# A change to a kernel

A Trainium2 kernel in Tile for eight cores. Each change is traced through the code before it is run; then its result is given, and at the end why.

## The inputs

From the reference program:

~~~python
kernel_name = 'mk_xattn_seq_d2_seqx_r2_ea539b'
~~~

The reference program's inputs, by name, type and shape, before any split over the cores:

~~~text
x: bfloat16 [4, 1024, 512]
ctx_768: bfloat16 [4, 1024, 384]
L0_xattn_Wq: bfloat16 [512, 1024]
L0_xattn_Wk: bfloat16 [384, 1024]
L0_xattn_Wv: bfloat16 [384, 1024]
L0_xattn_Wo: bfloat16 [1024, 512]
L0_xattn_bo: bfloat16 [512]
L0_xattn_gamma: bfloat16 [512]
L0_xattn_beta: bfloat16 [512]
L1_xattn_norm_w: bfloat16 [512]
L1_xattn_wq: bfloat16 [512, 512]
L1_xattn_wkv: bfloat16 [384, 1024]
L1_xattn_wout: bfloat16 [512, 512]
~~~

## The kernel

This version passes the check below.

~~~python
import ml_dtypes
import numpy as np
from collections import deque
from contextlib import ExitStack
from concourse import bass, mybir
from concourse.libnrt import PhysicalAddress, logical_to_physical_core_id
from concourse.kernels.custom_comms.operand import get_peer_info
F32 = mybir.dt.float32
BF = mybir.dt.bfloat16
ALU = mybir.AluOpType
ACTF = mybir.ActivationFunctionType
AX = mybir.AxisListType
ET = mybir.EngineType
P = 128
SHIFT = 30.0
RMIN, RMAX = 1e-36, 1e30
GROUPS = [list(range(8))]
def input_shard_spec():
    return {
        "x": (("core_a", "core_b"), "hbm", None),
        "ctx_768": (("core_a", "core_b"), "hbm", None),
    }
def _rope_tables():
    inv_freq = 1.0 / 10000.0 ** (np.arange(0, 32, 2, dtype=np.float32) / 32)
    t = np.arange(1024, dtype=np.float32)
    fr = np.einsum("i,j->ij", t, inv_freq).astype(np.float32)
    c, s = np.cos(fr), np.sin(fr)
    return np.ascontiguousarray(np.concatenate([c, c, -s, s], axis=-1).astype(ml_dtypes.bfloat16))
def _phys(arm, rank):
    base = arm.logical - arm.logical % 8
    phys = logical_to_physical_core_id(base + rank, arm.node_id_4)
    return PhysicalAddress.from_phys(phys, node_id=arm.node_id_4)
def _peer(arm, sender, rank):
    return get_peer_info(sender, _phys(arm, rank))
def kernel(tc, ins, outs):
    nc = tc.nc
    out = outs[0]
    pid = nc.sync.partition_id()
    half = pid % 2
    x_d = ins["x"].rearrange("a t d -> (a t) d")
    ctx_d = ins["ctx_768"].rearrange("a t d -> (a t) d")
    rope = nc.inline_tensor(_rope_tables(), name="rope_tab")
    ident_d = nc.inline_tensor(np.eye(128).astype(ml_dtypes.bfloat16), name="ident_tab")
    with ExitStack() as es:
        sb = es.enter_context(tc.tile_pool(name="sb", bufs=1))
        wk2 = es.enter_context(tc.tile_pool(name="wk2", bufs=2))
        pP = es.enter_context(tc.tile_pool(name="pP", bufs=6))
        psS = es.enter_context(tc.psum_pool(name="psS", bufs=3))
        psA = es.enter_context(tc.psum_pool(name="psA", bufs=1))
        psM = es.enter_context(tc.psum_pool(name="psM", bufs=1))
        mhalf = sb.tile([P, 16], F32, name="mhalf")
        nc.gpsimd.memset(mhalf[:], -0.5)
        ident = sb.tile([P, P], BF, name="ident")
        gb = sb.tile([P, 8], F32, name="gb")
        gam, bet = gb[:, 0:4], gb[:, 4:8]
        nw = sb.tile([P, 4], F32, name="nw")
        bo = sb.tile([P, 512], BF, name="bo")
        x_sb = sb.tile([P, 4, 512], BF, name="x_sb")
        ctx_sb = sb.tile([P, 4, 384], BF, name="ctx_sb")
        wk_sb = sb.tile([P, 3, 1024], BF, name="wk_sb")
        wq_sb = sb.tile([P, 4, 1024], BF, name="wq_sb", tag="wq")
        wv_sb = sb.tile([P, 3, 1024], BF, name="wv_sb")
        wo_sb = sb.tile([P, 8, 512], BF, name="wo_sb")
        w1q_sb = sb.tile([P, 4, 512], BF, name="w1q_sb")
        w1kv_sb = sb.tile([P, 3, 1024], BF, name="w1kv_sb")
        w1o_sb = sb.tile([P, 4, 512], BF, name="w1o_sb")
        rtab = sb.tile([P, 4, 4, 16], BF, name="rtab")
        x_r = x_d[:, :].rearrange("(n p) d -> p n d", p=P)
        ctx_r = ctx_d[:, :].rearrange("(n p) d -> p n d", p=P)
        wk_r = ins["L0_xattn_Wk"].rearrange("(k p) n -> p k n", p=P)
        wq_r = ins["L0_xattn_Wq"].rearrange("(k p) n -> p k n", p=P)
        wv_r = ins["L0_xattn_Wv"].rearrange("(k p) n -> p k n", p=P)
        small = sb.tile([P, 12], BF, name="small")
        nc.sync.dma_start(x_sb[:, 0:2, :], x_r[:, 0:2, :])
        nc.scalar.dma_start(ident[:], ident_d[:, :])
        nc.scalar.dma_start(ctx_sb[:], ctx_r)
        with nc.allow_non_contiguous_dma(reason="small"):
            nc.sync.dma_start(small[:, 0:4], ins["L0_xattn_gamma"].rearrange("(k p) -> p k", p=P))
            nc.sync.dma_start(small[:, 4:8], ins["L0_xattn_beta"].rearrange("(k p) -> p k", p=P))
        nc.sync.dma_start(wk_sb[:, :, 0:256], wk_r[:, :, 0:256])
        nc.scalar.dma_start(wq_sb[:, :, 0:256], wq_r[:, :, 0:256])
        nc.sync.dma_start(wv_sb[:, :, 0:512], wv_r[:, :, 0:512])
        nc.sync.dma_start(wk_sb[:, :, 256:1024], wk_r[:, :, 256:1024])
        nc.sync.dma_start(wq_sb[:, :, 256:1024], wq_r[:, :, 256:1024])
        nc.sync.dma_start(x_sb[:, 2:4, :], x_r[:, 2:4, :])
        nc.sync.dma_start(wv_sb[:, :, 512:1024], wv_r[:, :, 512:1024])
        with nc.allow_non_contiguous_dma(reason="small"):
            nc.sync.dma_start(small[:, 8:12], ins["L1_xattn_norm_w"].rearrange("(k p) -> p k", p=P))
        nc.sync.dma_start(bo[:], ins["L0_xattn_bo"].rearrange("(o n) -> o n", o=1).broadcast_to([P, 512]))
        nc.sync.dma_start(rtab[:].rearrange("p n a b -> p n (a b)"),
                          rope[bass.ds(half * 512, 512), :].rearrange("(n p) c -> p n c", p=P))
        nc.sync.dma_start(w1kv_sb[:], ins["L1_xattn_wkv"].rearrange("(k p) n -> p k n", p=P))
        nc.sync.dma_start(wo_sb[:], ins["L0_xattn_Wo"].rearrange("(k p) n -> p k n", p=P))
        nc.sync.dma_start(w1q_sb[:], ins["L1_xattn_wq"].rearrange("(k p) n -> p k n", p=P))
        nc.sync.dma_start(w1o_sb[:], ins["L1_xattn_wout"].rearrange("(k p) n -> p k n", p=P))
        KN, VN = 4 * 512, 4 * 8 * 65
        ctxT = sb.tile([P, 3, 512], BF, name="ctxT")
        hT = sb.tile([P, 4, 512], BF, name="hT", tag="hT")
        KVo = [sb.tile([P, KN + VN], BF, name=f"KVo{g}") for g in range(2)]
        KVr = [sb.tile([P, KN + VN], BF, name=f"KVr{g}") for g in range(2)]
        QT = sb.tile([P, 8, 512], BF, name="QT")
        part = sb.tile([P, 8, 260], F32, name="part", tag="part")
        cur = {}
        def alloc_o():
            cur["O"] = sb.tile([P, 4, 1024], BF, name="O", tag="O")
            cur["OT"] = sb.tile([P, 8, 512], BF, name="OT", tag="OT")
        alloc_o()
        x1 = sb.tile([P, 4, 512], F32, name="x1")
        K1N, V1N = 4 * 512, 4 * 16 * 33
        KV1o = sb.tile([P, K1N + V1N], BF, name="KV1o")
        KV1r = sb.tile([P, K1N + V1N], BF, name="KV1r")
        Q1z = sb.tile([P, 4, 4, 2, 128], BF, name="Q1z")
        q1t = sb.tile([P, 4, 2, 512], BF, name="q1t")
        k1n = sb.tile([P, 4, 512], BF, name="k1n", tag="k1n")
        rec = sb.tile([P, 128], F32, name="rec")
        R0 = rec[:, 0:64].rearrange("p (h q) -> p h q", q=4)
        R1 = rec[:, 64:128].rearrange("p (q h) -> p q h", q=4)
        okm = sb.tile([P, 128], BF, name="okm")
        ok = sb.tile([P, 2], F32, name="ok")
        okb = sb.tile([P, 2], BF, name="okb")
        okall = sb.tile([P, 8, 2], BF, name="okall")
        okc = sb.tile([P, 1], BF, name="okc")
        ones = sb.tile([P, 1], BF, name="ones")
        nc.vector.memset(ones[:], 1.0)
        count = sb.tile([1, 1], mybir.dt.int32, name="count")
        def kt_ap(t, g, p4):
            return t[g][:, p4 * 512:(p4 + 1) * 512]
        def v_ap(t, g):
            return t[g][:, KN:KN + VN].rearrange("p (k h d) -> p k h d", k=4, d=65)
        def v1_ap(t):
            return t[:, K1N:K1N + V1N].rearrange("p (k h d) -> p k h d", k=4, d=33)
        for g in range(2):
            nc.vector.memset(v_ap(KVo, g)[:, :, :, 64:65], 1.0)
        nc.vector.memset(v1_ap(KV1o)[:, :, :, 32:33], 1.0)
        def ring(name, shape, dt):
            return psS.tile(shape, dt, name=name, tag="S")
        def mbank(name, shape, dt):
            return psM.tile(shape, dt, name=name, tag="M")
        def ecopy(eng, dst, src):
            if eng == "a":
                nc.scalar.copy(dst, src)
            else:
                nc.vector.tensor_copy(dst, src)
        st = sb.tile([P, 4, 6], F32, name="st")
        mv = sb.tile([P, 4, 2], F32, name="mv")
        rstd = sb.tile([P, 4], F32, name="rstd")
        xh = sb.tile([P, 4, 512], BF, name="xh", tag="xh")
        def layernorm(b):
            for n in (2 * b, 2 * b + 1):
                nc.vector.bn_stats(st[:, n, :], x_sb[:, n, :])
                nc.vector.bn_aggr(mv[:, n, :], st[:, n, :])
            sl = slice(2 * b, 2 * b + 2)
            nc.vector.tensor_scalar(rstd[:, sl], mv[:, sl, 1], 1e-5, None, ALU.add)
            nc.gpsimd.tensor_tensor(rstd[:, sl], rstd[:, sl], mhalf[:, 0:2], ALU.pow)
            for n in (2 * b, 2 * b + 1):
                nc.vector.tensor_scalar(xh[:, n, :], x_sb[:, n, :], mv[:, n, 0:1], rstd[:, n:n + 1],
                                        ALU.subtract, ALU.mult)
        man = tc.manual_schedule(engines={ET.PE, ET.Activation, ET.DVE, ET.Pool})
        man.__enter__()
        warm = sb.tile([P, 512], BF, name="warm", tag="raw0")
        nc.vector.memset(warm[:], 0.0)
        wps = ring("warm", [P, 512], F32)
        for _ in range(9):
            nc.tensor.matmul(wps[:], lhsT=warm[:, 0:P], rhs=warm[:], start=True, stop=True)
        layernorm(0)
        nc.gpsimd.tensor_copy(gb[:], small[:, 0:8])
        def t_ctx():
            pa = ring("tp", [P, 1024], BF)
            pb = ring("tp", [P, 512], BF)
            for k in range(3):
                for n in range(4):
                    t, c = (pa, k * 4 + n) if k < 2 else (pb, n)
                    nc.tensor.transpose(t[:, c * P:(c + 1) * P], ctx_sb[:, n, k * P:(k + 1) * P], ident[:])
            nc.scalar.copy(ctxT[:, 0:2, :].rearrange("p k c -> p (k c)"), pa[:])
            nc.scalar.copy(ctxT[:, 2, :], pb[:])
        def h_evac(b, k, src, e):
            o = hT[:, k, b * 256:(b + 1) * 256]
            if e == "a":
                nc.scalar.activation(o, src, ACTF.Identity, bias=bet[:, k:k + 1], scale=gam[:, k:k + 1])
            else:
                nc.vector.tensor_scalar(o, src, gam[:, k:k + 1], bet[:, k:k + 1], ALU.mult, ALU.add)
        def t_h0():
            ps = [ring("tp", [P, 512], BF) for _ in range(2)]
            for n in range(2):
                for k in range(4):
                    nc.tensor.transpose(ps[k % 2][:, (k // 2) * 256 + n * P:(k // 2) * 256 + (n + 1) * P],
                                        xh[:, n, k * P:(k + 1) * P], ident[:])
            for k in range(4):
                h_evac(0, k, ps[k % 2][:, (k // 2) * 256:(k // 2 + 1) * 256], "va"[k % 2])
        def t_h1():
            ps = mbank("tp", [P, 1024], BF)
            for k in range(4):
                for n in range(2):
                    nc.tensor.transpose(ps[:, (k * 2 + n) * P:(k * 2 + n + 1) * P],
                                        xh[:, 2 + n, k * P:(k + 1) * P], ident[:])
            for k in range(4):
                h_evac(1, k, ps[:, k * 256:(k + 1) * 256], "v")
            yield 0
        def q_proj(b, p0, np_, e, al=mbank):
            ps = al("qp", [P, np_, 256], F32)
            for i in range(np_):
                p = p0 + i
                for k in range(4):
                    nc.tensor.matmul(ps[:, i, :], lhsT=wq_sb[:, k, p * P:(p + 1) * P],
                                     rhs=hT[:, k, b * 256:(b + 1) * 256], start=(k == 0), stop=(k == 3))
                if i < np_ - 1:
                    yield 1
            ecopy(e, QT[:, p0:p0 + np_, b * 256:(b + 1) * 256], ps[:])
            yield 0
        def k_proj(p0, np_, e, al=mbank):
            ps = al("kp", [P, np_, 512], F32)
            for i in range(np_):
                p = p0 + i
                for k in range(3):
                    nc.tensor.matmul(ps[:, i, :], lhsT=wk_sb[:, k, p * P:(p + 1) * P],
                                     rhs=ctxT[:, k, :], start=(k == 0), stop=(k == 2))
                if i < np_ - 1:
                    yield 1
            o = (p0 % 4) * 512
            ecopy(e, KVo[p0 // 4][:, o:o + 512 * np_], ps[:].rearrange("p a c -> p (a c)"))
            yield 0
        def v_proj(kt0, g, e):
            ps = ring("vp", [P, 2, 512], F32)
            for i in range(2):
                kt = kt0 + i
                for k in range(3):
                    nc.tensor.matmul(ps[:, i, :], lhsT=ctxT[:, k, kt * P:(kt + 1) * P],
                                     rhs=wv_sb[:, k, g * 512:(g + 1) * 512], start=(k == 0), stop=(k == 2))
            ecopy(e, v_ap(KVo, g)[:, kt0:kt0 + 2, :, 0:64], ps[:].rearrange("p a (h d) -> p a h d", d=64))
            yield 0
        def ot_tr(b, g, al=mbank):
            ps = al("otp", [P, 4, 256], BF)
            for i in range(4):
                p = 4 * g + i
                for n in range(2):
                    nc.tensor.transpose(ps[:, i, n * P:(n + 1) * P], cur["O"][:, 2 * b + n, p * P:(p + 1) * P], ident[:])
            nc.vector.tensor_copy(cur["OT"][:, 4 * g:4 * g + 4, b * 256:(b + 1) * 256], ps[:])
            yield 0
        rst = sb.tile([P, 4, 6], F32, name="rst")
        rmv = sb.tile([P, 4, 2], F32, name="rmv")
        rr = sb.tile([P, 4], F32, name="rr")
        xn = sb.tile([P, 4, 512], BF, name="xn", tag="xh")
        xnT = sb.tile([P, 4, 512], BF, name="xnT")
        def wo_proj(q):
            ps = mbank("wo", [P, 512], F32)
            for p in range(8):
                nc.tensor.matmul(ps[:], lhsT=cur["OT"][:, p, q * P:(q + 1) * P], rhs=wo_sb[:, p, :],
                                 start=(p == 0), stop=(p == 7))
                if p % 2 and p < 7:
                    yield 1
            nc.vector.scalar_tensor_tensor(x1[:, q, :], ps[:], 0.125, x1[:, q, :], ALU.mult, ALU.add)
            def post():
                nc.vector.bn_stats(rst[:, q, :], x1[:, q, :])
                nc.vector.bn_aggr(rmv[:, q, :], rst[:, q, :])
                yield 1
                nc.vector.scalar_tensor_tensor(rr[:, q:q + 1], rmv[:, q, 0:1], rmv[:, q, 0:1], rmv[:, q, 1:2],
                                               ALU.mult, ALU.add)
                nc.vector.tensor_scalar(rr[:, q:q + 1], rr[:, q:q + 1], 1e-5, None, ALU.add)
                nc.gpsimd.tensor_tensor(rr[:, q:q + 1], rr[:, q:q + 1], mhalf[:, 0:1], ALU.pow)
                yield 2
                nc.vector.tensor_scalar(xn[:, q, :], x1[:, q, :], rr[:, q:q + 1], None, ALU.mult)
            vq.append([0, post(), ("xn", q)])
            yield 0
        def xn_tr(q, al=mbank):
            ps = al("tp", [P, 512], BF)
            for k in range(4):
                nc.tensor.transpose(ps[:, k * P:(k + 1) * P], xn[:, q, k * P:(k + 1) * P], ident[:])
            nc.vector.tensor_copy(xnT[:, :, q * P:(q + 1) * P], ps[:].rearrange("p (k c) -> p k c", k=4))
            yield 0
        done = set()
        vq = deque()
        def rope_norm(raw, tab, write, qscale):
            t1 = wk2.tile([P, 512], BF, name="t1", tag="t1")
            t2 = wk2.tile([P, 512], BF, name="t2", tag="t2")
            ss = wk2.tile([P, 16], F32, name="ss", tag="ss")
            rnb = wk2.tile([P, 16], BF, name="rnb", tag="rnb")
            r4 = raw[:].rearrange("p (h a d) -> p h a d", a=2, d=16)
            o4 = t2[:].rearrange("p (h a d) -> p h a d", a=2, d=16)
            cosb = tab[:, 0:2, :].rearrange("p a d -> p (a d)").unsqueeze(1).broadcast_to([P, 16, 32])
            nsb = tab[:, 2, :].unsqueeze(1).broadcast_to([P, 16, 16])
            psb = tab[:, 3, :].unsqueeze(1).broadcast_to([P, 16, 16])
            nc.vector.tensor_tensor(t1[:].rearrange("p (h d) -> p h d", d=32),
                                    raw[:].rearrange("p (h d) -> p h d", d=32), cosb, ALU.mult)
            nc.vector.tensor_tensor(o4[:, :, 0, :], r4[:, :, 1, :], nsb, ALU.mult)
            nc.vector.tensor_tensor(o4[:, :, 1, :], r4[:, :, 0, :], psb, ALU.mult)
            yield 1
            nc.vector.tensor_tensor(t1[:], t1[:], t2[:], ALU.add)
            nc.vector.tensor_tensor(t2[:], t1[:], t1[:], ALU.mult)
            yield 1
            nc.vector.tensor_reduce(ss[:], t2[:].rearrange("p (h d) -> p h d", d=32), AX.X, ALU.add)
            nc.vector.tensor_scalar(ss[:], ss[:], 1e-24, qscale, ALU.max, ALU.mult)
            nc.gpsimd.tensor_tensor(rnb[:], ss[:], mhalf[:], ALU.pow)
            yield 4
            write(t1, rnb)
        def k1_proj(kt, e):
            ps = ring("k1p", [P, 512], F32)
            for k in range(3):
                nc.tensor.matmul(ps[:], lhsT=ctxT[:, k, kt * P:(kt + 1) * P], rhs=w1kv_sb[:, k, 0:512],
                                 start=(k == 0), stop=(k == 2))
            def wr(t1, rnb):
                nc.vector.tensor_tensor(k1n[:, kt, :].rearrange("p (h d) -> p h d", d=32),
                                        t1[:].rearrange("p (h d) -> p h d", d=32),
                                        rnb[:].unsqueeze(2).broadcast_to([P, 16, 32]), ALU.mult)
            kv = wk2.tile([P, 512], BF, name="raw", tag="raw")
            ecopy(e, kv[:], ps[:])
            vq.append([0, rope_norm(kv, rtab[:, kt], wr, 1.0), ("k1", kt)])
            yield 0
        def v1_proj(kt, e):
            ps = mbank("v1p", [P, 512], F32)
            for k in range(3):
                nc.tensor.matmul(ps[:], lhsT=ctxT[:, k, kt * P:(kt + 1) * P], rhs=w1kv_sb[:, k, 512:1024],
                                 start=(k == 0), stop=(k == 2))
            ecopy(e, v1_ap(KV1o)[:, kt, :, 0:32], ps[:].rearrange("p (h d) -> p h d", d=32))
            yield 0
        def k1_tr(kt):
            ps = mbank("k1t", [P, 4, P], BF)
            for t in range(4):
                nc.tensor.transpose(ps[:, t, :], k1n[:, kt, t * P:(t + 1) * P], ident[:])
            nc.vector.tensor_copy(KV1o[:, 0:K1N].rearrange("p (t c) -> p t c", t=4)[:, :, kt * P:(kt + 1) * P], ps[:])
            yield 0
        def q1_proj(q):
            ps = mbank("q1p", [P, 512], F32)
            for k in range(4):
                nc.tensor.matmul(ps[:], lhsT=xnT[:, k, q * P:(q + 1) * P], rhs=w1q_sb[:, k, :],
                                 start=(k == 0), stop=(k == 3))
                if k == 1:
                    yield 1
            def wr(t1, rnb):
                for par in range(2):
                    nc.vector.tensor_tensor(
                        q1t[:, q, par, :].rearrange("p (h a d) -> p h a d", a=2, d=32)[:, :, par, :],
                        t1[:].rearrange("p (h a d) -> p h a d", a=2, d=32)[:, :, par, :],
                        rnb[:].rearrange("p (h a) -> p h a", a=2)[:, :, par].unsqueeze(2).broadcast_to([P, 8, 32]),
                        ALU.mult)
            raw = wk2.tile([P, 512], BF, name="raw", tag="raw")
            nc.vector.tensor_copy(raw[:], ps[:])
            vq.append([0, rope_norm(raw, rtab[:, q], wr, 1.0 / 32.0), ("q1", q)])
            yield 0
        def q1_tr(q, al=mbank):
            ps = al("q1tp", [P, 1024], BF)
            for i in range(8):
                t, par = i // 2, i % 2
                nc.tensor.transpose(ps[:, i * P:(i + 1) * P], q1t[:, q, par, t * P:(t + 1) * P], ident[:])
            nc.vector.tensor_copy(Q1z[:, q].rearrange("p t a c -> p (t a c)"), ps[:])
            yield 0
        O1 = sb.tile([P, 4, 512], BF, name="O1", tag="k1n")
        O1T = sb.tile([P, 4, 512], BF, name="O1T")
        yb = sb.tile([P, 4, 512], BF, name="yb")
        evs = {}
        def o1_tr(q, al=mbank):
            ps = al("o1t", [P, 512], BF)
            for k in range(4):
                nc.tensor.transpose(ps[:, k * P:(k + 1) * P], O1[:, q, k * P:(k + 1) * P], ident[:])
            nc.vector.tensor_copy(O1T[:, :, q * P:(q + 1) * P], ps[:].rearrange("p (k c) -> p k c", k=4))
            yield 0
        def w1o_proj(q):
            ps = mbank("w1o", [P, 512], F32)
            for k in range(4):
                nc.tensor.matmul(ps[:], lhsT=O1T[:, k, q * P:(q + 1) * P], rhs=w1o_sb[:, k, :],
                                 start=(k == 0), stop=(k == 3))
                if k == 1:
                    yield 1
            nc.vector.tensor_tensor(yb[:, q, :], ps[:], x1[:, q, :], ALU.add)
            yield 0
        def check(c, i):
            nc.vector.tensor_scalar(okm[:, c], rec[:, c], RMIN, None, ALU.is_ge)
            nc.vector.scalar_tensor_tensor(okm[:, c], rec[:, c], RMAX, okm[:, c], ALU.is_le, ALU.mult)
            nc.vector.tensor_reduce(ok[:, i:i + 1], okm[:, c], AX.X, ALU.min)
        def share_flags():
            nc.vector.tensor_tensor(okb[:], ok[:, 0:1].broadcast_to([P, 2]), ok[:, 1:2].broadcast_to([P, 2]), ALU.min)
            with tc.collective(replica_groups=GROUPS, shared_outs=[okall[:]], sems=1, stream="flags") as cc:
                inc = cc.remote_dma_broadcast_einops(okall[:], okb[:], remote_sem=cc.sems[0], repeat="R p f -> S p R f")
                cc.wait_inc(cc.sems[0], inc, acquire=[okall[:]])
        def count_flags():
            nc.vector.tensor_reduce(okc[:], okall[:].rearrange("p r f -> p (r f)"), AX.X, ALU.min)
            ps = psA.tile([1, 1], F32, name="cnt", tag="acc")
            nc.tensor.matmul(ps[:], lhsT=okc[:], rhs=ones[:], start=True, stop=True)
            nc.vector.tensor_copy(count[:], ps[:])
        last = {}
        def last_part(u, tr):
            for k in (2 * u, 2 * u + 1):
                nc.tensor.transpose(tr[:, (k % 2) * P:(k % 2 + 1) * P], O1[:, 3, k * P:(k + 1) * P], ident[:])
            nc.vector.tensor_copy(O1T[:, 2 * u:2 * u + 2, 384:512], tr[:].rearrange("p (k c) -> p k c", k=2))
        def last_mm(u, c):
            for k in (2 * u, 2 * u + 1):
                nc.tensor.matmul(last["ps"][:, c], lhsT=O1T[:, k, 384:512], rhs=w1o_sb[:, k, c],
                                 start=(u == 0 and k == 0 and c.start == 0), stop=(k == 3), skip_group_check=True)
        halves = slice(0, 256), slice(256, 512)
        def last_head():
            last_part(0, ring("o1t", [P, 256], BF))
            last["ps"] = mbank("w1o", [P, 512], F32)
            last_mm(0, slice(0, 512))
        def last_tail():
            last_part(1, ring("o1t", [P, 256], BF))
            check(slice(112, 128), 1)
            share_flags()
            for c in halves:
                last_mm(1, c)
                nc.vector.tensor_tensor(yb[:, 3, c], last["ps"][:, c], x1[:, 3, c], ALU.add)
            send_out(3, halves)
        o5 = out.rearrange("b (h n p) d -> (b h) n p d", h=2, p=P)
        evs = {}
        def out_buf(q):
            evs[q] = sb.tile([P, 7, 512], BF, name=f"ev{q}", tag=("wq", "part", "OT", "O")[q])
        def send_out(q, parts=(slice(0, 512),), name="out"):
            out_buf(q)
            ev = evs[q]
            with tc.collective(replica_groups=GROUPS, shared_outs=[ev[:, :, c] for c in parts], sems=len(parts),
                               stream=f"{name}{q}") as cc:
                for arm in tc.SwitchCoreId([ET.Pool, ET.SP], n=128):
                    r = arm.logical % 8
                    pr = _peer(arm, arm.pa, 0) if r else None
                    if not r:
                        cc.wait_entry_barrier(synchronizes=[])
                        inc = sum(bin(_peer(arm, _phys(arm, k), 0).peer_dma_mask).count("1") for k in range(1, 8))
                    for c, sem in zip(parts, cc.sems):
                        if r:
                            cc.remote_dma(ev[:, r - 1, c], yb[:, q, c], remote_sem=sem, pid=pr.peer_pid,
                                          routing_id=pr.peer_routing_id, dma_engine_mask=pr.peer_dma_mask)
                        else:
                            nc.sync.dma_start(o5[0, q, :, c], yb[:, q, c])
                            cc.wait_inc(sem, inc, acquire=[ev[:, :, c]])
                            nc.sync.dma_start(o5[1:8, q, :, c].rearrange("r p d -> p r d"), ev[:, :, c])
        def pair_send(pieces, name):
            with tc.collective(replica_groups=GROUPS, shared_outs=[d[:] for d, _ in pieces],
                               sems=len(pieces), stream=name) as cc:
                for arm in tc.SwitchCoreId([ET.Pool], n=128):
                    pr = _peer(arm, arm.pa, (arm.logical % 8) ^ 1)
                    for (d, s), sem in zip(pieces, cc.sems):
                        cc.remote_dma(d[:], s[:], remote_sem=sem, pid=pr.peer_pid, routing_id=pr.peer_routing_id,
                                      dma_engine_mask=pr.peer_dma_mask)
                        cc.wait_inc(sem, bin(pr.peer_dma_mask).count("1"), acquire=[d[:]])
        def send_kv(g):
            pair_send([(KVr[g], KVo[g])], f"kv{g}")
        def send_kv1():
            pair_send([(KV1r, KV1o)], "l1")
        chunks = []
        for p in range(8):
            for kp in range(2):
                chunks.append(("A", 0, p, kp))
        for p in range(8):
            for kp in range(2, 4):
                chunks.append(("B", 0, p, kp))
        for p in range(8):
            for kp in range(4):
                chunks.append(("C", 1, p, kp))
        for q in range(4):
            for tp in range(2):
                for kt in range(8):
                    chunks.append(("D", q, tp, kt))
        n = len(chunks)
        st_S, st_P, acc = {}, {}, {}
        def src0(kt):
            return (KVo, kt) if kt < 4 else (KVr, kt - 4)
        def S(i):
            kind, b, u, kk = chunks[i]
            s = psS.tile([P, 2, 512], F32, name="S", tag="S")
            if kind != "D":
                for j in range(2):
                    T, kt = src0(2 * kk + j)
                    for h in range(2):
                        r = slice(64 * h, 64 * h + 64)
                        nc.tensor.matmul(s[:, h, j * 256:(j + 1) * 256],
                                         lhsT=kt_ap(T, u // 4, u % 4)[r, kt * P:(kt + 1) * P],
                                         rhs=QT[r, u, b * 256:(b + 1) * 256], start=True, stop=True,
                                         skip_group_check=True)
            else:
                T, kt = (KV1o, kk) if kk < 4 else (KV1r, kk - 4)
                for h in range(2):
                    r = slice(64 * h, 64 * h + 64)
                    for tt in range(2):
                        c = (2 * u + tt) * 512 + kt * P
                        nc.tensor.matmul(s[:, h, tt * 256:(tt + 1) * 256], lhsT=T[r, c:c + P],
                                         rhs=Q1z[r, b, 2 * u + tt].rearrange("p a c -> p (a c)"),
                                         start=True, stop=True, skip_group_check=True)
            st_S[i] = s
        def E(i):
            kind = chunks[i][0]
            pt = pP.tile([P, 2, 512], BF, name="Pt", tag="Pt")
            nc.scalar.activation(pt[:], st_S.pop(i)[:], ACTF.Exp, bias=(0.0 if kind == "D" else -SHIFT))
            st_P[i] = pt
        def A(i):
            kind, b, u, kk = chunks[i]
            pt = st_P.pop(i)
            if kind != "D":
                first, last = kk == (2 if kind == "B" else 0), kk == (1 if kind == "A" else 3)
                if first:
                    acc[0] = psA.tile([P, 512], F32, name="acc", tag="acc")
                a = acc[0]
                for j in range(2):
                    T, kt = src0(2 * kk + j)
                    for h in range(2):
                        for q in range(2):
                            o = (h * 2 + q) * 65
                            nc.tensor.matmul(a[:, o:o + 65],
                                             lhsT=pt[:, h, j * 256 + q * P:j * 256 + (q + 1) * P],
                                             rhs=v_ap(T, u // 4)[:, kt, 2 * (u % 4) + h, :],
                                             start=(first and j == 0 and h == 0 and q == 0),
                                             stop=(last and j == 1), skip_group_check=True)
                if last:
                    if kind == "A":
                        nc.vector.tensor_copy(part[:, u, :], a[:, 0:260])
                        return
                    t = a
                    if kind == "B":
                        t = wk2.tile([P, 260], F32, name="tot", tag="tot")
                        nc.vector.tensor_tensor(t[:], a[:, 0:260], part[:, u, :], ALU.add)
                    tv = t[:, 0:260].rearrange("p (h q d) -> p h q d", h=2, d=65)
                    rc = R0[:, 2 * u:2 * u + 2, 2 * b:2 * b + 2]
                    nc.vector.reciprocal(rc, tv[:, :, :, 64])
                    nc.vector.tensor_tensor(
                        cur["O"][:, 2 * b:2 * b + 2, u * P:(u + 1) * P].rearrange("p q (h d) -> p h q d", h=2),
                        tv[:, :, :, 0:64], rc.unsqueeze(3).broadcast_to([P, 2, 2, 64]), ALU.mult)
            else:
                if kk == 0:
                    acc[0] = psA.tile([P, 512], F32, name="acc", tag="acc")
                a = acc[0]
                T, kt = (KV1o, kk) if kk < 4 else (KV1r, kk - 4)
                for i in range(8):
                    tt, h, par = i // 4, (i // 2) % 2, i % 2
                    c = tt * 256 + par * P
                    nc.tensor.matmul(a[:, i * 33:(i + 1) * 33], lhsT=pt[:, h, c:c + P],
                                     rhs=v1_ap(T)[:, kt, 8 * u + i, :],
                                     start=(kk == 0 and i == 0), stop=(kk == 7), skip_group_check=True)
                if kk == 7:
                    tv = a[:, 0:264].rearrange("p (h d) -> p h d", d=33)
                    rc = R1[:, b, 8 * u:8 * u + 8]
                    nc.vector.reciprocal(rc, tv[:, :, 32])
                    nc.vector.tensor_tensor(
                        O1[:, b, u * 256:(u + 1) * 256].rearrange("p (h d) -> p h d", d=32),
                        tv[:, :, 0:32], rc.unsqueeze(2).broadcast_to([P, 8, 32]), ALU.mult)
        def run(g):
            if g is not None:
                for _ in g:
                    pass
        def x1_init(q):
            nc.gpsimd.tensor_tensor(x1[:, q, :], x_sb[:, q, :], bo[:], ALU.add)
        def w1q_scale(k):
            nc.gpsimd.tensor_scalar(w1q_sb[:, k, :], w1q_sb[:, k, :], nw[:, k:k + 1], 0.0, ALU.mult, ALU.add)
        def q1t_zero():
            nc.gpsimd.tensor_copy(nw[:], small[:, 8:12])
            nc.gpsimd.memset(q1t[:], 0.0)
        slots = {}
        def at(slot, fn, *a, step=0, q=1):
            slots.setdefault(slot, []).append((fn, a, step, q))
        at(0, v_proj, 2, 0, "a", q=0)
        at(0, k_proj, 2, 1, "v")
        at(0, q_proj, 0, 2, 2, "v", ring, q=0)
        at(1, layernorm, 1)
        at(2, k_proj, 3, 1, "v")
        at(3, v_proj, 0, 1, "a", q=0)
        at(3, q1t_zero)
        at(4, k_proj, 4, 1, "v")
        at(4, q_proj, 0, 4, 2, "v", ring, q=0)
        at(4, send_kv, 0)
        at(6, k_proj, 5, 1, "v")
        at(7, v_proj, 2, 1, "a", q=0)
        at(8, k_proj, 6, 1, "v")
        at(8, q_proj, 0, 6, 2, "v", ring, q=0)
        at(10, k_proj, 7, 1, "v")
        at(11, t_h1)
        at(12, k1_proj, 0, "v", q=0)
        at(13, send_kv, 1)
        at(15, v1_proj, 0, "a")
        at(16, k1_proj, 1, "v", q=0)
        at(19, v1_proj, 1, "a")
        at(20, q_proj, 1, 0, 2, "a", ring, q=0)
        at(22, k1_proj, 2, "v", q=0)
        at(24, k1_tr, 0)
        at(25, v1_proj, 2, "a")
        at(26, k1_proj, 3, "v", q=0)
        at(29, ot_tr, 0, 0)
        at(30, q_proj, 1, 2, 2, "a", ring, q=0)
        at(31, k1_tr, 1)
        at(33, ot_tr, 0, 1)
        at(34, wo_proj, 0, step=1)
        at(39, v1_proj, 3, "a")
        at(40, k1_tr, 2)
        at(41, k1_tr, 3)
        at(41, send_kv1)
        at(42, q_proj, 1, 4, 2, "a", ring, q=0)
        at(43, xn_tr, 0)
        at(44, q1_proj, 0, step=1)
        at(48, q_proj, 1, 6, 2, "a", ring, q=0)
        at(49, ot_tr, 1, 0)
        at(50, wo_proj, 1, step=1)
        at(57, q1_tr, 0)
        at(58, xn_tr, 1)
        at(59, q1_proj, 1, step=1)
        at(65, ot_tr, 1, 1, ring, q=0)
        at(66, wo_proj, 2, step=1)
        at(71, wo_proj, 3, step=2)
        at(73, q1_tr, 1, ring, q=0)
        at(77, xn_tr, 2, ring, q=0)
        at(78, q1_proj, 2, step=2)
        at(82, o1_tr, 0, ring, q=0)
        at(82, w1o_proj, 0, step=2)
        at(85, send_out, 0)
        at(85, xn_tr, 3, ring, q=0)
        at(86, q1_proj, 3, step=2)
        at(89, q1_tr, 2, ring, q=0)
        at(98, o1_tr, 1, ring, q=0)
        at(99, q1_tr, 3, ring, q=0)
        at(100, w1o_proj, 1, step=2)
        at(103, send_out, 1)
        at(114, o1_tr, 2, ring, q=0)
        at(116, w1o_proj, 2, step=2)
        at(119, send_out, 2)
        at(121, last_head)
        at(119, check, slice(0, 112), 0)
        for i in range(4):
            at((13, 18, 22, 26)[i], x1_init, i)
            at(29 + 2 * i, w1q_scale, i)
        needs = {k1_tr: "k1", q1_tr: "q1", xn_tr: "xn"}
        queues = deque(), deque()
        def bg(slot):
            for fn, a, step, q in slots.pop(slot, ()):
                queues[q].append([fn, a, step, slot])
            for run_q in queues:
                while run_q and run_q[0][3] <= slot:
                    it = run_q[0]
                    if it[0] in needs and (needs[it[0]], it[1][0]) not in done:
                        break
                    if it[0] is not None:
                        it[1], it[0] = it[0](*it[1]), None
                    while it[1] is not None and next(it[1], 0):
                        if it[2]:
                            it[3] = slot + it[2]
                            break
                    else:
                        run_q.popleft()
            j = slot + 1
            if slot % 2 == 0 and (j < 32 or (j < 64 and j % 4 == 3) or j % 8 == 7):
                return
            for job in vq:
                if job[0] <= slot:
                    w = next(job[1], 0)
                    job[0] = slot + w
                    if not w:
                        vq.remove(job)
                        done.add(job[2])
                    break
        def exact_head(lhsT, ks, vs, d, o):
            s = ring("xs", [P, 1024], F32)
            for i, k in enumerate(ks):
                nc.tensor.matmul(s[:, i * 512:(i + 1) * 512], lhsT=lhsT, rhs=k, start=True, stop=True)
            nmx = wk2.tile([P, 1], F32, name="nmx", tag="nmx")
            den = wk2.tile([P, 1], F32, name="den", tag="den")
            nc.vector.tensor_reduce(nmx[:], s[:], AX.X, ALU.max, negate=True)
            pe = pP.tile([P, 1024], BF, name="pe", tag="Pt")
            nc.scalar.activation(pe[:], s[:], ACTF.Exp, bias=nmx[:], accum_out=den[:])
            nc.vector.reciprocal(den[:], den[:])
            tp = ring("xt", [P, 1024], BF)
            for k in range(8):
                nc.tensor.transpose(tp[:, k * P:(k + 1) * P], pe[:, k * P:(k + 1) * P], ident[:])
            pt = pP.tile([P, 1024], BF, name="pet", tag="Pt")
            nc.vector.tensor_copy(pt[:], tp[:])
            a = psA.tile([P, 64], F32, name="xa", tag="acc")
            for k in range(8):
                nc.tensor.matmul(a[:, 0:d], lhsT=pt[:, k * P:(k + 1) * P], rhs=vs[k], start=(k == 0), stop=(k == 7))
            nc.vector.tensor_scalar(o, a[:, 0:d], den[:], None, ALU.mult)
        def exact():
            def flush():
                while vq:
                    job = vq.popleft()
                    for _ in job[1]:
                        pass
            alloc_o()
            for q in range(4):
                nc.vector.tensor_tensor(x1[:, q, :], x_sb[:, q, :], bo[:], ALU.add)
                for h in range(16):
                    u, r = h // 2, slice(64 * (h % 2), 64 * (h % 2) + 64)
                    exact_head(QT[r, u, q * P:(q + 1) * P], [kt_ap(T, u // 4, u % 4)[r, :] for T in (KVo, KVr)],
                               [v_ap(T, u // 4)[:, k, h % 8, 0:64] for T in (KVo, KVr) for k in range(4)], 64,
                               cur["O"][:, q, h * 64:(h + 1) * 64])
            for b in range(2):
                for g in range(2):
                    run(ot_tr(b, g))
            for q in range(4):
                run(wo_proj(q))
                flush()
                run(xn_tr(q))
                run(q1_proj(q))
                flush()
                run(q1_tr(q))
                for h in range(16):
                    t, r, par = h // 4, slice(64 * ((h // 2) % 2), 64 * ((h // 2) % 2) + 64), h % 2
                    exact_head(Q1z[r, q, t, par, :], [T[r, t * 512:(t + 1) * 512] for T in (KV1o, KV1r)],
                               [v1_ap(T)[:, k, h, 0:32] for T in (KV1o, KV1r) for k in range(4)], 32,
                               O1[:, q, h * 32:(h + 1) * 32])
                run(o1_tr(q))
                run(w1o_proj(q))
            for q in range(4):
                send_out(q, name="exact")
        t_ctx()
        t_h0()
        run(k_proj(0, 1, "a"))
        run(q_proj(0, 0, 1, "v", ring))
        S(0)
        E(0)
        S(1)
        E(1)
        run(k_proj(1, 1, "a"))
        run(q_proj(0, 1, 1, "v", ring))
        run(v_proj(0, 0, "v"))
        nper = n // 2
        for m in range(nper):
            for j in (2 * m + 2, 2 * m + 3):
                if j < n:
                    S(j)
                    E(j)
            bg(2 * m)
            for j in (2 * m, 2 * m + 1):
                A(j)
            bg(2 * m + 1)
        assert not slots and not any(queues) and not vq
        last_tail()
        count_flags()
        with tc.If(nc.values_load(count[0:1, 0:1], min_val=0, max_val=P) < P):
            exact()
        man.__exit__(None, None, None)
~~~

## The check

Each version is built for the chip and then run in the instruction-level simulator with its race detector on. The run must end, and the outputs must be finite and agree with the reference within bounds. A version can fail by a data race, a semaphore race, a deadlock, NaN or inf, wrong values, a read of memory that it has not written, or a refusal by the build. The simulator fills memory that was never written with NaN and refuses most reads of bytes that still belong to an earlier tile. Tile gives a tile its slot at its first write; tiles of one tag take their slots in the order in which the code first writes them, while other ready work may be reordered; a deadlock over slots is found when the kernel is built. The race detector takes semaphore waits and drains, with what follows from them, as order. Queue order serves between TensorE's matmuls and transposes, except in the row-tile case below; on another engine it does not order a compute instruction's write after an earlier compute instruction's read, whatever the distance. It also counts as data races, when nothing orders them, two engines on one PSUM bank and 32-partition quadrant, reads included; two matmuls from different row tiles of one tiling mode into one bank and quadrant; and two Pool instructions in which different Q7 cores both read or both write the same 16 partitions, the cores being counted from each operand's start partition. A wait on an engine's compute instruction covers its earlier compute instructions. Most reads of SBUF or PSUM bytes last written under another tensor's name are refused, padding included.

## Change 1, to the kernel above

~~~diff
--- before.py
+++ after.py
@@ -109,8 +109,8 @@
         K1N, V1N = 4 * 512, 4 * 16 * 33
         KV1o = sb.tile([P, K1N + V1N], BF, name="KV1o")
         KV1r = sb.tile([P, K1N + V1N], BF, name="KV1r")
-        Q1z = sb.tile([P, 4, 4, 2, 128], BF, name="Q1z")
-        q1t = sb.tile([P, 4, 2, 512], BF, name="q1t")
+        Q1T = sb.tile([P, 4, 4, 128], BF, name="Q1T")
+        q1n = sb.tile([P, 4, 512], BF, name="q1n")
         k1n = sb.tile([P, 4, 512], BF, name="k1n", tag="k1n")
         rec = sb.tile([P, 128], F32, name="rec")
         R0 = rec[:, 0:64].rearrange("p (h q) -> p h q", q=4)
@@ -326,22 +326,18 @@
                 if k == 1:
                     yield 1
             def wr(t1, rnb):
-                for par in range(2):
-                    nc.vector.tensor_tensor(
-                        q1t[:, q, par, :].rearrange("p (h a d) -> p h a d", a=2, d=32)[:, :, par, :],
-                        t1[:].rearrange("p (h a d) -> p h a d", a=2, d=32)[:, :, par, :],
-                        rnb[:].rearrange("p (h a) -> p h a", a=2)[:, :, par].unsqueeze(2).broadcast_to([P, 8, 32]),
-                        ALU.mult)
+                nc.vector.tensor_tensor(q1n[:, q, :].rearrange("p (h d) -> p h d", d=32),
+                                        t1[:].rearrange("p (h d) -> p h d", d=32),
+                                        rnb[:].unsqueeze(2).broadcast_to([P, 16, 32]), ALU.mult)
             raw = wk2.tile([P, 512], BF, name="raw", tag="raw")
             nc.vector.tensor_copy(raw[:], ps[:])
             vq.append([0, rope_norm(raw, rtab[:, q], wr, 1.0 / 32.0), ("q1", q)])
             yield 0
         def q1_tr(q, al=mbank):
-            ps = al("q1tp", [P, 1024], BF)
-            for i in range(8):
-                t, par = i // 2, i % 2
-                nc.tensor.transpose(ps[:, i * P:(i + 1) * P], q1t[:, q, par, t * P:(t + 1) * P], ident[:])
-            nc.vector.tensor_copy(Q1z[:, q].rearrange("p t a c -> p (t a c)"), ps[:])
+            ps = al("q1tp", [P, 4, 128], BF)
+            for t in range(4):
+                nc.tensor.transpose(ps[:, t, :], q1n[:, q, t * P:(t + 1) * P], ident[:])
+            nc.vector.tensor_copy(Q1T[:, q], ps[:])
             yield 0
         O1 = sb.tile([P, 4, 512], BF, name="O1", tag="k1n")
         O1T = sb.tile([P, 4, 512], BF, name="O1T")
@@ -435,45 +431,49 @@
         def send_kv1():
             pair_send([(KV1r, KV1o)], "l1")
         chunks = []
+        def unit(kind, b, u, ks):
+            chunks.extend((kind, b, u, k) for k in ks)
         for p in range(8):
-            for kp in range(2):
-                chunks.append(("A", 0, p, kp))
+            unit("A", 0, p, range(2))
         for p in range(8):
-            for kp in range(2, 4):
-                chunks.append(("B", 0, p, kp))
-        for p in range(8):
-            for kp in range(4):
-                chunks.append(("C", 1, p, kp))
-        for q in range(4):
-            for tp in range(2):
-                for kt in range(8):
-                    chunks.append(("D", q, tp, kt))
+            unit("B", 0, p, range(2, 4))
+        for c in "C0 C1 C2 C3 C4 C5 D00 C6 C7 D01 D10 D11 D20 D21 D30 D31".split():
+            if c[0] == "C":
+                unit("C", 1, int(c[1]), range(4))
+            else:
+                unit("D", int(c[1]), int(c[2]), range(8))
         n = len(chunks)
+        ends = {i for i in range(n) if i + 1 == n or chunks[i][:3] != chunks[i + 1][:3]}
         st_S, st_P, acc = {}, {}, {}
         def src0(kt):
             return (KVo, kt) if kt < 4 else (KVr, kt - 4)
+        def src1(kt):
+            return (KV1o, kt) if kt < 4 else (KV1r, kt - 4)
         def S(i):
             kind, b, u, kk = chunks[i]
             s = psS.tile([P, 2, 512], F32, name="S", tag="S")
-            if kind != "D":
-                for j in range(2):
-                    T, kt = src0(2 * kk + j)
-                    for h in range(2):
-                        r = slice(64 * h, 64 * h + 64)
-                        nc.tensor.matmul(s[:, h, j * 256:(j + 1) * 256],
-                                         lhsT=kt_ap(T, u // 4, u % 4)[r, kt * P:(kt + 1) * P],
-                                         rhs=QT[r, u, b * 256:(b + 1) * 256], start=True, stop=True,
-                                         skip_group_check=True)
-            else:
-                T, kt = (KV1o, kk) if kk < 4 else (KV1r, kk - 4)
+            for j in range(2):
+                T, kt = src0(2 * kk + j)
                 for h in range(2):
                     r = slice(64 * h, 64 * h + 64)
-                    for tt in range(2):
-                        c = (2 * u + tt) * 512 + kt * P
-                        nc.tensor.matmul(s[:, h, tt * 256:(tt + 1) * 256], lhsT=T[r, c:c + P],
-                                         rhs=Q1z[r, b, 2 * u + tt].rearrange("p a c -> p (a c)"),
+                    nc.tensor.matmul(s[:, h, j * 256:(j + 1) * 256],
+                                     lhsT=kt_ap(T, u // 4, u % 4)[r, kt * P:(kt + 1) * P],
+                                     rhs=QT[r, u, b * 256:(b + 1) * 256], start=True, stop=True,
+                                     skip_group_check=True)
+            st_S[i] = s
+        def S1(i):
+            _, b, u, kk = chunks[i]
+            s = [psS.tile([P, 2, 512], F32, name="S", tag="S") for _ in range(2)]
+            for j in range(2):
+                T, kt = src1(kk + j)
+                for tt in range(2):
+                    c = (2 * u + tt) * 512 + kt * P
+                    o = j * 256 + tt * P
+                    for g in range(4):
+                        r = slice(32 * g, 32 * g + 32)
+                        nc.tensor.matmul(s[g // 2][:, g % 2, o:o + P], lhsT=T[r, c:c + P], rhs=Q1T[r, b, 2 * u + tt, :],
                                          start=True, stop=True, skip_group_check=True)
-            st_S[i] = s
+            st_S[i], st_S[i + 1] = s
         def E(i):
             kind = chunks[i][0]
             pt = pP.tile([P, 2, 512], BF, name="Pt", tag="Pt")
@@ -515,13 +515,15 @@
                 if kk == 0:
                     acc[0] = psA.tile([P, 512], F32, name="acc", tag="acc")
                 a = acc[0]
-                T, kt = (KV1o, kk) if kk < 4 else (KV1r, kk - 4)
-                for i in range(8):
-                    tt, h, par = i // 4, (i // 2) % 2, i % 2
-                    c = tt * 256 + par * P
-                    nc.tensor.matmul(a[:, i * 33:(i + 1) * 33], lhsT=pt[:, h, c:c + P],
-                                     rhs=v1_ap(T)[:, kt, 8 * u + i, :],
-                                     start=(kk == 0 and i == 0), stop=(kk == 7), skip_group_check=True)
+                for j in range(2):
+                    T, kt = src1(kk - kk % 2 + j)
+                    for tt in range(2):
+                        for h in range(2):
+                            i, c = 4 * tt + 2 * (kk % 2) + h, j * 256 + tt * P
+                            nc.tensor.matmul(a[:, i * 33:(i + 1) * 33], lhsT=pt[:, h, c:c + P],
+                                             rhs=v1_ap(T)[:, kt, 8 * u + i, :],
+                                             start=(kk == 0 and j + tt + h == 0), stop=(kk >= 6 and j == 1),
+                                             skip_group_check=True)
                 if kk == 7:
                     tv = a[:, 0:264].rearrange("p (h d) -> p h d", d=33)
                     rc = R1[:, b, 8 * u:8 * u + 8]
@@ -537,9 +539,8 @@
             nc.gpsimd.tensor_tensor(x1[:, q, :], x_sb[:, q, :], bo[:], ALU.add)
         def w1q_scale(k):
             nc.gpsimd.tensor_scalar(w1q_sb[:, k, :], w1q_sb[:, k, :], nw[:, k:k + 1], 0.0, ALU.mult, ALU.add)
-        def q1t_zero():
+        def nw_cast():
             nc.gpsimd.tensor_copy(nw[:], small[:, 8:12])
-            nc.gpsimd.memset(q1t[:], 0.0)
         slots = {}
         def at(slot, fn, *a, step=0, q=1):
             slots.setdefault(slot, []).append((fn, a, step, q))
@@ -549,7 +550,7 @@
         at(1, layernorm, 1)
         at(2, k_proj, 3, 1, "v")
         at(3, v_proj, 0, 1, "a", q=0)
-        at(3, q1t_zero)
+        at(3, nw_cast)
         at(4, k_proj, 4, 1, "v")
         at(4, q_proj, 0, 4, 2, "v", ring, q=0)
         at(4, send_kv, 0)
@@ -563,51 +564,51 @@
         at(13, send_kv, 1)
         at(15, v1_proj, 0, "a")
         at(16, k1_proj, 1, "v", q=0)
-        at(19, v1_proj, 1, "a")
-        at(20, q_proj, 1, 0, 2, "a", ring, q=0)
-        at(22, k1_proj, 2, "v", q=0)
-        at(24, k1_tr, 0)
-        at(25, v1_proj, 2, "a")
-        at(26, k1_proj, 3, "v", q=0)
+        at(18, v1_proj, 1, "a")
+        at(20, k1_proj, 2, "v", q=0)
+        at(22, k1_tr, 0)
+        at(23, q_proj, 1, 0, 2, "a", ring, q=0)
+        at(25, k1_proj, 3, "v", q=0)
+        at(26, v1_proj, 2, "a")
+        at(28, k1_tr, 1)
         at(29, ot_tr, 0, 0)
-        at(30, q_proj, 1, 2, 2, "a", ring, q=0)
-        at(31, k1_tr, 1)
+        at(31, v1_proj, 3, "a")
         at(33, ot_tr, 0, 1)
         at(34, wo_proj, 0, step=1)
-        at(39, v1_proj, 3, "a")
-        at(40, k1_tr, 2)
-        at(41, k1_tr, 3)
-        at(41, send_kv1)
-        at(42, q_proj, 1, 4, 2, "a", ring, q=0)
+        at(31, q_proj, 1, 2, 2, "a", ring, q=0)
+        at(38, k1_tr, 2)
+        at(40, k1_tr, 3)
+        at(40, send_kv1)
+        at(41, q_proj, 1, 4, 2, "a", ring, q=0)
         at(43, xn_tr, 0)
         at(44, q1_proj, 0, step=1)
-        at(48, q_proj, 1, 6, 2, "a", ring, q=0)
         at(49, ot_tr, 1, 0)
-        at(50, wo_proj, 1, step=1)
-        at(57, q1_tr, 0)
-        at(58, xn_tr, 1)
-        at(59, q1_proj, 1, step=1)
-        at(65, ot_tr, 1, 1, ring, q=0)
-        at(66, wo_proj, 2, step=1)
-        at(71, wo_proj, 3, step=2)
-        at(73, q1_tr, 1, ring, q=0)
-        at(77, xn_tr, 2, ring, q=0)
-        at(78, q1_proj, 2, step=2)
-        at(82, o1_tr, 0, ring, q=0)
-        at(82, w1o_proj, 0, step=2)
-        at(85, send_out, 0)
-        at(85, xn_tr, 3, ring, q=0)
-        at(86, q1_proj, 3, step=2)
-        at(89, q1_tr, 2, ring, q=0)
-        at(98, o1_tr, 1, ring, q=0)
-        at(99, q1_tr, 3, ring, q=0)
-        at(100, w1o_proj, 1, step=2)
+        at(51, q1_tr, 0)
+        at(53, q_proj, 1, 6, 2, "a", ring, q=0)
+        at(57, wo_proj, 1, step=1)
+        at(66, xn_tr, 1)
+        at(67, q1_proj, 1, step=1)
+        at(73, ot_tr, 1, 1)
+        at(74, wo_proj, 2, step=1)
+        at(75, q1_tr, 1)
+        at(79, wo_proj, 3, step=2)
+        at(81, o1_tr, 0)
+        at(83, xn_tr, 2)
+        at(84, q1_proj, 2, step=2)
+        at(87, w1o_proj, 0, step=2)
+        at(90, send_out, 0)
+        at(91, q1_tr, 2)
+        at(92, xn_tr, 3)
+        at(93, q1_proj, 3, step=2)
+        at(97, o1_tr, 1)
+        at(99, w1o_proj, 1, step=2)
         at(103, send_out, 1)
-        at(114, o1_tr, 2, ring, q=0)
-        at(116, w1o_proj, 2, step=2)
-        at(119, send_out, 2)
+        at(104, q1_tr, 3)
+        at(113, o1_tr, 2)
+        at(115, w1o_proj, 2, step=2)
+        at(118, send_out, 2)
+        at(119, check, slice(0, 112), 0)
         at(121, last_head)
-        at(119, check, slice(0, 112), 0)
         for i in range(4):
             at((13, 18, 22, 26)[i], x1_init, i)
             at(29 + 2 * i, w1q_scale, i)
@@ -630,7 +631,7 @@
                     else:
                         run_q.popleft()
             j = slot + 1
-            if slot % 2 == 0 and (j < 32 or (j < 64 and j % 4 == 3) or j % 8 == 7):
+            if slot % 2 == 0 and j in ends:
                 return
             for job in vq:
                 if job[0] <= slot:
@@ -684,8 +685,8 @@
                 flush()
                 run(q1_tr(q))
                 for h in range(16):
-                    t, r, par = h // 4, slice(64 * ((h // 2) % 2), 64 * ((h // 2) % 2) + 64), h % 2
-                    exact_head(Q1z[r, q, t, par, :], [T[r, t * 512:(t + 1) * 512] for T in (KV1o, KV1r)],
+                    t, r = h // 4, slice(32 * (h % 4), 32 * (h % 4) + 32)
+                    exact_head(Q1T[r, q, t, :], [T[r, t * 512:(t + 1) * 512] for T in (KV1o, KV1r)],
                                [v1_ap(T)[:, k, h, 0:32] for T in (KV1o, KV1r) for k in range(4)], 32,
                                O1[:, q, h * 32:(h + 1) * 32])
                 run(o1_tr(q))
@@ -705,8 +706,13 @@
         run(v_proj(0, 0, "v"))
         nper = n // 2
         for m in range(nper):
-            for j in (2 * m + 2, 2 * m + 3):
-                if j < n:
+            j = 2 * m + 2
+            if j < n and chunks[j][0] == "D":
+                S1(j)
+                E(j)
+                E(j + 1)
+            elif j < n:
+                for j in (j, j + 1):
                     S(j)
                     E(j)
             bg(2 * m)
~~~

### Trace

**Step 1. Hunks in diff order.**
- Buffers: `Q1z` and `q1t` become `Q1T` [P,4,4,128] and `q1n` [P,4,512], both bf16 in `sb`.
- `q1_proj`'s `wr` and `q1_tr`: one multiply into `q1n`, four transposes, one copy into `Q1T[:, q]`.
- Chunk list: D00 now sits between C5 and C6. `ends`, `src1` and `S1` are new, and `S` loses its D branch.
- `A`, D branch: pairs two `kt` per chunk.
- `q1t_zero` becomes `nw_cast`, without the memset.
- Slot table: many jobs move. `ot_tr(1,1)`, `xn_tr`, `q1_tr` and `o1_tr` leave `ring, q=0` for `mbank, q=1`.
- `bg`: the skip test becomes `j in ends`.
- `exact`: 32-row slices of `Q1T`.
- Main loop: `S1(j)`, `E(j)`, `E(j + 1)` for D.

**Step 2. New buffers and the dropped memset.** `Q1z` and `q1t` took 8192 bytes per partition each; `Q1T` and `q1n` take 4096 each, so space shrinks. Did the zeroes matter? `q1t` held each head with its partner zeroed. `wr` now fills all 512 columns of `q1n[:, q, :]` (16 heads by 32), so no byte depends on the memset. The four transposes fill 4·128 bf16 columns, 1024 bytes, inside one bank. `nw_cast` still writes `nw` before `w1q_scale` reads it.

**Step 3. `S1` and PSUM banks.** Each S tile is [P,2,512] fp32, two banks. Row group g writes `s[g // 2][:, g % 2, o:o + P]`: g=0 and g=1 take the two banks of s[0], g=2 and g=3 those of s[1]. Could two row tiles meet in one bank? The Trainium skill's PSUM page says different row tiles may not share a bank at once; here each of the four owns one. Operand starts are 0/32/64/96, equal on both sides, which the TensorE page allows. o = j·256 + tt·128 covers 0, 128, 256, 384 and fills the 512 columns. Every matmul is a single `start=True`, so clearing the bank's bits harms nothing.

**Step 4. Slots of tag S.** `S1` holds two of three slots. Earlier S tiles have their `E` earlier in the code, and the ring q_proj jobs have step 0, so they finish within one slot. No first write waits on a later instruction.

**Step 5. Arithmetic of `A`.** Chunk kk uses s[kk%2], so head i = 4·tt + 2·(kk%2) + h matches g = 2·(kk%2) + h. The `kt` pair is kk − kk%2 + j: 0,1 at kk=0 and kk=1; 4,5 at kk=4; 6,7 at kk=7. `start` fires once, at kk=0. Chunk kk=1 then finds its own columns' bits clear and overwrites. The mapping is correct, and the unit's end at kk=7 still divides.

**Step 6. The issue rule.** Chunks: A 0–15, B 16–31, C0–C5 32–55, D00 56–63, C6 64–67, C7 68–71, D01 72–79, D10 80–87, D11 88–95, D20 96–103, D21 104–111, D30 112–119, D31 120–127. At trip m, chunk 2m+2 is issued before `bg(2 * m)`. Chunk j (even) therefore sees jobs run up to slot j−3. QT for block 1 is written at 23, 31, 41 and 53, before chunks 32, 40, 48 and 64 need slots 29, 37, 45 and 61. Those are in time.

**Step 7. Is `Q1T[:, 0]` written before `S1(56)`, that is by slot 53?** In vq, k1(0) is done at 21, k1(1) at 29, k1(2) at 36 and k1(3) at 41. `wo_proj(0)` runs 34–37; xn0 is done at 43. `k1_tr(3)` and `send_kv1` run at 42. `xn_tr(0)` runs at 44, and `q1_proj(0)` at 44 and 45. Its rope job steps at 45, 47 (46 is skipped, 47 being an end) and 48, then waits 4 and is done at 52. The queues run before vq within `bg`, so `q1_tr(0)` runs at 53. It is just in time.

**Step 8. `Q1T[:, 1]` before `S1(80)`, by slot 77?** `wo_proj(1)` runs 57–60; xn1 is done at 63. `q1_proj(1)` runs at 67 and 68; rope steps at 68, 69, 71, done at 75. `q1_tr(1)` stands behind `wo_proj(2)`, which takes 74, 75, 76, 77; in `bg(77)` it finishes and `q1_tr(1)` follows. Again just in time.

**Step 9. `Q1T[:, 2]` before `S1(96)`, by slot 93?** xn2 enters vq at 77, steps at 77 and 79, and is done at 81. `at(79, wo_proj, 3, step=2)` yields three times: it occupies the head of queue 1 at 79, 81, 83 and ends at 85. Only then do `o1_tr(0)`, `xn_tr(2)` and the first half of `q1_proj(2)` run, all in `bg(85)`. With step 2, `q1_proj(2)` ends at 87 and appends its rope job.

In vq, xn3 (appended at 85) stands ahead:
- 85: xn3, first step, next at 86.
- 86: skipped, 87 being an end.
- 87: xn3, second step, next at 89.
- 88: q1(2), first step, next at 89.
- 89: xn3 is done.
- 90: q1(2), second step.
- 91: q1(2), `yield 4`, next at 95.
- 95: `write(t1, rnb)` runs and ("q1", 2) enters `done`.

`q1_tr(2)`, listed at 91, meets `if it[0] in needs and (needs[it[0]], it[1][0]) not in done: break` through slot 95 and runs in `bg(96)`.

But `S1(96)` is issued at m=47, before `bg(94)`, and `S1(98)` at m=48, before `bg(96)`. Both read `rhs=Q1T[r, b, 2 * u + tt, :]` with b=2. The only writer is `nc.vector.tensor_copy(Q1T[:, q], ps[:])` for q=2, later in the code. Could Tile hold the read for it? A later write can only be ordered after the earlier read, and PE order is fixed by `manual_schedule`. `Q1T` has its own tag with bufs=1, so those bytes were written by nobody under that name. This is a certain read of unwritten memory.

**Step 10. Remaining places.** After 96, `q1_proj(3)` ends at 98, its rope job is done at 104, and `q1_tr(3)` runs at 105, before the limit of 109. `exact` slices match heads 4t+g. The `o1_tr` jobs come after their A units: O1[0] after A(79), at 85.

**Step 11. Weighing.** Bank use, slots and head mapping hold. The one fault is fixed by the Python order on every schedule: at chunk 96 the PE reads `Q1T[:, 2]` before any write. The forecast is a refusal for reading memory never written; NaN in the scores is the second way it might be reported.

Verdict before the run: it reads memory that it has not written, or goes out of bounds (chance of passing: 4 in 100).

### Result

The version read memory that it had not written, or went out of bounds.

~~~text
concourse.bass_interp.WorkerFailure: Worker process crashed during simulation: 1 (exit code 1), 2 (exit code 1), 3 (exit code 1), 4 (exit code 1), 5 (exit code 1), 6 (exit code 1), 7 (exit code 1), 8 (exit code 1)
Worker 1 raised RuntimeError: Attempt to read data for sbuf tensor Q1T_163 (id: 35) accessed memory that's uninitialized
(The other workers' errors are in this exception's `raised`, and on stderr.)
~~~

## Why change 1 failed

Another version passed the same check. Against the failing version:

~~~diff
--- before.py
+++ after.py
@@ -571,39 +571,39 @@
         at(25, k1_proj, 3, "v", q=0)
         at(26, v1_proj, 2, "a")
         at(28, k1_tr, 1)
-        at(29, ot_tr, 0, 0)
+        at(30, ot_tr, 0, 0)
         at(31, v1_proj, 3, "a")
         at(33, ot_tr, 0, 1)
         at(34, wo_proj, 0, step=1)
         at(31, q_proj, 1, 2, 2, "a", ring, q=0)
         at(38, k1_tr, 2)
-        at(40, k1_tr, 3)
-        at(40, send_kv1)
         at(41, q_proj, 1, 4, 2, "a", ring, q=0)
+        at(42, k1_tr, 3)
+        at(42, send_kv1)
         at(43, xn_tr, 0)
         at(44, q1_proj, 0, step=1)
         at(49, ot_tr, 1, 0)
-        at(51, q1_tr, 0)
         at(53, q_proj, 1, 6, 2, "a", ring, q=0)
+        at(53, q1_tr, 0)
         at(57, wo_proj, 1, step=1)
         at(66, xn_tr, 1)
         at(67, q1_proj, 1, step=1)
         at(73, ot_tr, 1, 1)
         at(74, wo_proj, 2, step=1)
-        at(75, q1_tr, 1)
-        at(79, wo_proj, 3, step=2)
+        at(77, q1_tr, 1)
         at(81, o1_tr, 0)
-        at(83, xn_tr, 2)
-        at(84, q1_proj, 2, step=2)
-        at(87, w1o_proj, 0, step=2)
-        at(90, send_out, 0)
-        at(91, q1_tr, 2)
-        at(92, xn_tr, 3)
-        at(93, q1_proj, 3, step=2)
-        at(97, o1_tr, 1)
-        at(99, w1o_proj, 1, step=2)
+        at(82, xn_tr, 2)
+        at(83, q1_proj, 2, step=1)
+        at(85, wo_proj, 3, step=1)
+        at(89, w1o_proj, 0, step=1)
+        at(91, send_out, 0)
+        at(92, q1_tr, 2)
+        at(94, xn_tr, 3)
+        at(95, q1_proj, 3, step=1)
+        at(98, o1_tr, 1)
+        at(100, w1o_proj, 1, step=2)
         at(103, send_out, 1)
-        at(104, q1_tr, 3)
+        at(106, q1_tr, 3)
         at(113, o1_tr, 2)
         at(115, w1o_proj, 2, step=2)
         at(118, send_out, 2)
~~~

The main loop issues `S1(j)` for j = 2m+2 before `bg(2 * m)`, so a D unit that starts at chunk j sees only background jobs run through slot j−3. D20 starts at chunk 96, so `Q1T[:, 2]` must be written by slot 93.

`at(79, wo_proj, 3, step=2)` yields three times and holds the head of queue 1 at 79, 81 and 83, ending at 85. Behind it, `xn_tr(2)` and the first part of `q1_proj(2)` run at 85, and `q1_proj(2)` ends at 87. Its rope job queues behind xn3, steps at 88, 90 and 91, and finishes at 95. The `needs` test therefore holds `q1_tr(2)` until `bg(96)`. `S1(96)` and `S1(98)` have by then read bytes that nobody wrote. The message names only `Q1T`; by count q=2 is the only block read before its write, since q=0 is written at 53, q=1 at 77 and q=3 at 105, within their limits of 53, 77 and 109.

The repair puts `xn_tr(2)` at 82, `q1_proj(2)` at 83 with `step=1`, and `wo_proj(3)` after them at 85 with `step=1`. The rope job steps at 84, 85 and 87 and ends at 91, so `q1_tr(2)` runs at 92. That cures the fault.

The rule comes from the code's issue order and the message. A chip would be harmed (not run): the scores would use stale SBUF bytes, since the only write comes later in the code.

The trace in hindsight. The forecast was right. Step 9 decided it; its slots recount exactly, as do those of steps 6 to 8 and 10. Step 1 overstates: "`ot_tr(1,1)`, `xn_tr`, `q1_tr` and `o1_tr` leave `ring, q=0`"; `xn_tr(0)`, `xn_tr(1)` and `q1_tr(0)` already used `mbank` in queue 1, and only the later ones moved. Nothing followed from that. "PE order is fixed by `manual_schedule`" in step 9 rests on the builder's behaviour, which is not printed. The result settles that the read was not held back for the later write; it does not name q=2. The bank and head mapping of steps 3 and 5 is left untouched by the repair, and that version passed.

To carry over. When jobs move into one in-order background queue, count by hand the slot at which each gated producer really runs, multi-step jobs ahead of it and the shared vector queue included, and compare it with the last slot run before the consumer is issued.
